# A change to a kernel

A Trainium2 kernel in Tile for eight cores. Each change is traced through the code before it is run; then its result is given, and at the end why.

## The inputs

From the reference program:

~~~python
kernel_name = 'mk_adaln_d1_jaxref_r8_bd6605'
~~~

The reference program's inputs, by name, type and shape, before any split over the cores:

~~~text
L0_attn_x: bfloat16 [1, 1024, 512]
L0_attn_in_proj_w: bfloat16 [18560, 512]
L0_attn_conv_w: bfloat16 [10240, 1, 4]
L0_attn_conv_b: bfloat16 [10240]
L0_attn_dt_bias: bfloat16 [128]
L0_attn_A_log: bfloat16 [128]
L0_attn_D: bfloat16 [128]
L0_attn_norm_w: bfloat16 [8192]
L0_attn_out_proj_w: bfloat16 [512, 8192]
L0_ffn_weight: bfloat16 [512, 512]
L0_ffn_bias: bfloat16 [512]
L0_c: bfloat16 [1, 512]
L0_wmod: bfloat16 [512, 3072]
~~~

## The kernel

This version passes the check below.

~~~python
from concourse import mybir
import concourse.bass as bass
BF = mybir.dt.bfloat16
F32 = mybir.dt.float32
ALU = mybir.AluOpType
AF = mybir.ActivationFunctionType
S = 1024
HID = 512
NCH = 8
CL = 128
HPC = 16
GROUPS = [list(range(8))]
PE_CONV = (6, 7, 8, 9)
G0 = 5
PE_CONV1 = (7,)
def input_shard_spec():
    ax = ("core_a", "core_b", "hbm")
    return {
        "L0_attn_dt_bias": (ax,),
        "L0_attn_A_log": (ax,),
        "L0_attn_D": (ax,),
        "L0_attn_norm_w": (ax,),
        "L0_attn_out_proj_w": (None, ax),
        "L0_wmod": (None, ax),
    }
def kernel(tc, ins, outs):
    nc = tc.nc
    out = outs[0]
    x = ins["L0_attn_x"]
    w_in = ins["L0_attn_in_proj_w"]
    conv_w = ins["L0_attn_conv_w"]
    conv_b = ins["L0_attn_conv_b"]
    w_out = ins["L0_attn_out_proj_w"]
    wmod = ins["L0_wmod"]
    V, A, P, T, SY = nc.vector, nc.scalar, nc.gpsimd, nc.tensor, nc.sync
    ACT_ENG, DVE_ENG = mybir.EngineType.Activation, mybir.EngineType.DVE
    pid = nc.partition_id()
    with (
        tc.sbuf_pool(name="const", bufs=1) as cp,
        tc.sbuf_pool(name="work", bufs=2) as wp,
        tc.psum_pool(name="ps", bufs=2) as pp,
    ):
        def after(inst, first):
            tc.add_manual_dep(inst.ins, first.ins.name, mybir.DependencyInfo(mybir.DependencyClass.Sync, mybir.DependencyReason.DATA), reason="load behind the gather")
        xo = cp.tile([128, HID], BF, name="xo")
        SY.dma_start(out=xo[:], in_=x[0, bass.ds(pid * 128, 128), :])
        cT = cp.tile([128, 4], BF, name="cT")
        A.dma_start(out=cT[:], in_=ins["L0_c"].rearrange("o (k p) -> p (o k)", p=128))
        wm = cp.tile([128, 4, 384], BF, name="wm")
        A.dma_start(out=wm[:], in_=wmod.rearrange("(k p) c -> p k c", p=128))
        wraw = cp.tile([128, 18, HID], BF, name="wraw")
        wdt = cp.tile([16, HID], BF, name="wdt")
        SY.dma_start(out=wraw[:, 0, :], in_=w_in[bass.ds(pid * 128 + 16384, 128), :])
        SY.dma_start(out=wraw[:, 1, :], in_=w_in[bass.ds(pid * 128 + 17408, 128), :])
        SY.dma_start(out=wdt[:], in_=w_in[bass.ds(pid * 16 + 18432, 16), :])
        for i in range(2):
            SY.dma_start(out=wraw[:, 2 + 4 * i:6 + 4 * i, :], in_=w_in[bass.ds(pid * 1024 + (8192 + 512 * i), 512), :].rearrange("(t p) d -> p t d", p=128))
        ident = cp.tile([128, 128], BF, name="ident")
        P.memset(ident[:], 1.0)
        P.affine_select(out=ident[:], in_=ident[:], pattern=[[1, 128]], compare_op=ALU.is_equal, fill=0.0, base=0, channel_multiplier=-1)
        mhalf = cp.tile([128, 8], F32, name="mhalf")
        V.memset(mhalf[:], -0.5)
        epst = cp.tile([128, 1], F32, name="epst")
        V.memset(epst[:], 1e-5)
        ones = cp.tile([128, 128], BF, name="ones")
        V.memset(ones[:], 1.0)
        A.preload_act_table_set("natural_log_exp_and_others")
        cw = cp.tile([128, 10, 4], BF, name="cw")
        cb = cp.tile([128, 10], BF, name="cb")
        dtb = cp.tile([128, HPC], BF, name="dtb")
        alog = cp.tile([128, HPC], BF, name="alog")
        P.dma_start(out=cw[:, 0:1, :], in_=conv_w[bass.ds(pid * 128 + 8192, 128), :, :].rearrange("p a k -> p a k"))
        P.dma_start(out=cw[:, 1:2, :], in_=conv_w[bass.ds(pid * 128 + 9216, 128), :, :].rearrange("p a k -> p a k"))
        P.dma_start(out=cw[:, 2:10, :], in_=conv_w[bass.ds(pid * 1024, 1024), :, :].rearrange("(t p) a k -> p t (a k)", p=128))
        SY.dma_start(out=dtb[:], in_=ins["L0_attn_dt_bias"][:].unsqueeze(0).broadcast_to([128, HPC]))
        SY.dma_start(out=alog[:], in_=ins["L0_attn_A_log"][:].unsqueeze(0).broadcast_to([128, HPC]))
        tri = cp.tile([128, 128], BF, name="tri")
        P.memset(tri[:], 1.0)
        P.affine_select(out=tri[:], in_=tri[:], pattern=[[1, 128]], compare_op=ALU.is_ge, fill=0.0, base=0, channel_multiplier=-1)
        ut = cp.tile([128, 128], BF, name="ut")
        P.memset(ut[:], 1.0)
        P.affine_select(out=ut[:], in_=ut[:], pattern=[[-1, 128]], compare_op=ALU.is_gt, fill=0.0, base=0, channel_multiplier=1)
        halo = cp.tile([128, 10, 4], BF, name="halo")
        P.memset(halo[:], 0.0)
        wT = cp.tile([128, 4, 18, 128], BF, name="wT")
        hT = cp.tile([128, NCH, 4, CL], BF, name="hT")
        modv = cp.tile([128, 8, 3], F32, name="modv")
        mod = modv[:].rearrange("p r c -> p (r c)")
        evac = [0]
        def w_tile(t, tag="tp", dve=False):
            tp = pp.tile([128, 512], BF, name="tp", tag=tag)
            for k in range(4):
                T.transpose(tp[:, k * 128:(k + 1) * 128], wraw[:, t, k * 128:(k + 1) * 128], ident[:])
            evac[0] += 1
            if dve or evac[0] % 2:
                V.tensor_copy(wT[:, :, t, :], tp[:].rearrange("p (k e) -> p k e", k=4))
            else:
                A.copy(wT[:, :, t, :], tp[:].rearrange("p (k e) -> p k e", k=4))
        with tc.manual_schedule(engines={ACT_ENG, DVE_ENG, mybir.EngineType.SP, mybir.EngineType.PE, mybir.EngineType.Pool}):
            st1 = cp.tile([128, 6], F32, name="st1")
            mv1 = cp.tile([128, 2], F32, name="mv1")
            V.bn_stats(st1[:], xo[:])
            V.bn_aggr(mv1[:], st1[:])
            ce = cp.tile([128, 4], F32, name="ce")
            A.activation(ce[:], cT[:], AF.Exp, scale=-1.0)
            lnv = cp.tile([128, 1], F32, name="lnv")
            A.activation(lnv[:], mv1[:, 1:2], AF.Ln, bias=epst[:])
            rs1 = cp.tile([128, 1], F32, name="rs1")
            A.activation(rs1[:], lnv[:], AF.Exp, scale=-0.5)
            csf = cp.tile([128, 4], F32, name="csf")
            V.tensor_scalar(ce[:], ce[:], 1.0, None, ALU.add)
            V.reciprocal(ce[:], ce[:])
            V.tensor_tensor(csf[:], cT[:], ce[:], ALU.mult)
            cs = cp.tile([128, 4, 2], BF, name="cs")
            V.tensor_copy(cs[:, :, 0], csf[:])
            V.tensor_tensor(cs[:, :, 1], csf[:], cs[:, :, 0], ALU.subtract)
            xn1 = cp.tile([128, HID], BF, name="xn1")
            V.tensor_scalar(xn1[:], xo[:], mv1[:, 0:1], rs1[:], ALU.subtract, ALU.mult)
            with tc.collective(replica_groups=GROUPS, shared_outs=[hT[:], modv[:]], sems=2) as cc:
                tp = pp.tile([128, 512], BF, name="tp", tag="tp")
                for k in range(4):
                    T.transpose(tp[:, k * 128:(k + 1) * 128], xn1[:, k * 128:(k + 1) * 128], ident[:])
                hs = cp.tile([128, 4, CL], BF, name="hs")
                hcopy = V.tensor_copy(hs[:].rearrange("p k t -> p (k t)"), tp[:])
                inc = cc.remote_dma_broadcast_einops(hT[:], hs[:], remote_sem=cc.sems[1], repeat="R p k t -> S p R k t")
                cc.wait_inc(cc.sems[1], inc, acquire=[hT[:]])
                mps = pp.tile([128, 3, 2], F32, name="mps", tag="yp")
                for v in range(3):
                    for k in range(4):
                        T.matmul(mps[:, v, :], lhsT=wm[:, k, v * 128:(v + 1) * 128], rhs=cs[:, k, :], start=(k == 0), stop=(k == 3))
                mown = cp.tile([128, 3], F32, name="mown")
                V.tensor_reduce(mown[:], mps[:], axis=mybir.AxisListType.X, op=ALU.add)
                inc = cc.remote_dma_broadcast_einops(modv[:], mown[:], remote_sem=cc.sems[0], repeat="R p v -> S p R v")
                cc.wait_inc(cc.sems[0], inc, acquire=[modv[:]])
            cwf = cp.tile([128, 10, 4], F32, name="cwf")
            P.tensor_copy(cwf[:], cw[:])
            dgw = cp.tile([128, len(PE_CONV), 4, 128], BF, name="dgw")
            for n, t in enumerate(PE_CONV):
                for q in range(4):
                    P.tensor_scalar(dgw[:, n, q, :], ident[:], cwf[:, t, q:q + 1], None, ALU.mult)
            after(SY.dma_start(out=cb[:, 0:1], in_=conv_b[bass.ds(pid * 128 + 8192, 128)].rearrange("(p a) -> p a", a=1)), hcopy)
            SY.dma_start(out=cb[:, 1:2], in_=conv_b[bass.ds(pid * 128 + 9216, 128)].rearrange("(p a) -> p a", a=1))
            SY.dma_start(out=cb[:, 2:10], in_=conv_b[bass.ds(pid * 1024, 1024)].rearrange("(t p) -> p t", p=128))
            dd = cp.tile([128, 8], BF, name="dd")
            dv = ins["L0_attn_D"][:].rearrange("(t two) -> two t", two=2)
            for i in range(2):
                after(SY.dma_start(out=dd[i * 64:(i + 1) * 64, :], in_=dv[i:i + 1, :].broadcast_to([64, 8])), hcopy)
            woraw = cp.tile([128, 4, 1024], BF, name="woraw")
            after(SY.dma_start(out=woraw[:], in_=w_out.rearrange("(t p) i -> p t i", p=128)), hcopy)
            nw = cp.tile([128, 8], BF, name="nw")
            after(SY.dma_start(out=nw[:], in_=ins["L0_attn_norm_w"][:].rearrange("(t p) -> p t", p=128)), hcopy)
            for i in range(2):
                after(SY.dma_start(out=wraw[:, 10 + 4 * i:14 + 4 * i, :], in_=w_in[bass.ds(pid * 1024 + 512 * i, 512), :].rearrange("(t p) d -> p t d", p=128)), hcopy)
            wfraw = cp.tile([128, 4, HID], BF, name="wfraw")
            after(SY.dma_start(out=wfraw[:], in_=ins["L0_ffn_weight"].rearrange("(t p) i -> p t i", p=128)), hcopy)
            fbias = cp.tile([128, 4], BF, name="fbias")
            after(SY.dma_start(out=fbias[:], in_=ins["L0_ffn_bias"][:].rearrange("(t p) -> p t", p=128)), hcopy)
            xown = [cp.tile([16 * G0, HID], BF, name="xown0"), cp.tile([128 - 16 * G0, HID], BF, name="xown1")]
            for z in range(NCH):
                g_, zz = (0, z) if z < G0 else (1, z - G0)
                after(SY.dma_start(out=xown[g_][16 * zz:16 * zz + 16, :], in_=x[0, bass.ds(pid * 16 + 128 * z, 16), :]), hcopy)
            for t in range(2):
                w_tile(t)
            wdT = cp.tile([128, 4, 16], BF, name="wdT")
            tp = pp.tile([128, 512], BF, name="tp", tag="tp")
            for k in range(4):
                T.transpose(tp[:, k * 16:(k + 1) * 16], wdt[:, k * 128:(k + 1) * 128], ident[0:16, 0:16])
            V.tensor_copy(wdT[:].rearrange("p k c -> p (k c)"), tp[:, 0:64])
            eal = cp.tile([128, HPC], F32, name="eal")
            for t in range(2, 10):
                w_tile(t, ("dp", "tp")[t % 2])
                if t == 3:
                    A.activation(eal[:], alog[:], AF.Exp)
            V.tensor_scalar(mod[:, 4:8], mod[:, 4:8], 1.0, None, ALU.add)
            for k in range(4):
                V.tensor_scalar(hT[:, 0:4, k, :], hT[:, 0:4, k, :], mod[:, 4 + k:5 + k], mod[:, k:k + 1], ALU.mult, ALU.add)
            for k in range(4):
                if k < 2:
                    mod_done = V.tensor_scalar(hT[:, 4:8, k, :], hT[:, 4:8, k, :], mod[:, 4 + k:5 + k], mod[:, k:k + 1], ALU.mult, ALU.add)
                else:
                    A.activation(hT[:, 4:8, k, :], hT[:, 4:8, k, :], AF.Identity, scale=mod[:, 4 + k:5 + k], bias=mod[:, k:k + 1])
            dps = pp.tile([128, NCH, HPC], F32, name="dps", tag="yp")
            for z in range(NCH):
                for k in range(4):
                    T.matmul(dps[:, z, :], lhsT=hT[:, z, k, :], rhs=wdT[:, k, :], start=(k == 0), stop=(k == 3))
            zt = cp.tile([128, NCH, HPC], F32, name="zt")
            V.tensor_tensor(zt[:], dps[:], dtb[:].unsqueeze(1).broadcast_to([128, NCH, HPC]), ALU.add)
            za = cp.tile([128, NCH, HPC], F32, name="za")
            A.activation(za[:], zt[:], AF.Abs)
            A.activation(za[:], za[:], AF.Exp, scale=-1.0)
            A.activation(za[:], za[:], AF.Ln, bias=1.0)
            dt = cp.tile([128, NCH, HPC], F32, name="dt")
            V.scalar_tensor_tensor(dt[:], zt[:], 0.0, za[:], ALU.max, ALU.add)
            V.tensor_scalar(dt[:], dt[:], 100.0, 0.0, ALU.min, ALU.max)
            av = cp.tile([128, NCH, HPC], BF, name="av")
            V.scalar_tensor_tensor(av[:], dt[:], -1.0, eal[:].unsqueeze(1).broadcast_to([128, NCH, HPC]), ALU.mult, ALU.mult)
        dec = cp.tile([128, 3, NCH, HPC], F32, name="dec")
        cbf = cp.tile([128, 10], F32, name="cbf")
        xs = cp.tile([128, 10, S], BF, name="xs")
        sg = cp.tile([128, 8, S], BF, name="sg")
        def in_proj_mm(t, hf):
            ps = pp.tile([128, 4, CL], F32, name="ips", tag="ip")
            for k in range(4):
                T.matmul(ps[:], lhsT=wT[:, k, t, :], rhs=hT[:, 4 * hf:4 * hf + 4, k, :], start=(k == 0), stop=(k == 3))
            return ps[:].rearrange("p a b -> p (a b)")
        def gate(j, hf, ps):
            A.activation(sg[:, j, hf * 512:(hf + 1) * 512], ps, AF.Silu)
        def conv_u(t, hf, ps):
            u = wp.tile([128, 516], BF, name="u", bufs=6)
            V.tensor_copy(u[:, 0:4], halo[:, t, :])
            A.copy(u[:, 4:516], ps)
            if hf == 0:
                V.tensor_copy(halo[:, t, :], u[:, 512:516])
            return u
        def conv_dve(t, u):
            pr = wp.tile([128, 4, 512], BF, name="pr", bufs=1)
            for q in range(4):
                V.tensor_scalar(pr[:, q, :], u[:, 1 + q:513 + q], cwf[:, t, q:q + 1], None, ALU.mult)
            V.tensor_tensor(pr[:, 0:2, :], pr[:, 0:2, :], pr[:, 2:4, :], ALU.add)
            co = wp.tile([128, 512], BF, name="co", bufs=6)
            V.tensor_tensor(co[:], pr[:, 0, :], pr[:, 1, :], ALU.add)
            return co
        def conv_pe(t, u, tag):
            ps = pp.tile([128, 512], F32, name="cps", tag=tag)
            for q in range(4):
                T.matmul(ps[:], lhsT=dgw[:, PE_CONV.index(t), q, :], rhs=u[:, 1 + q:513 + q], start=(q == 0), stop=(q == 3))
            return ps
        def conv_silu(t, hf, co):
            A.activation(xs[:, t, hf * 512:(hf + 1) * 512], co[:], AF.Silu, bias=cbf[:, t:t + 1])
        ems, ras, sv = {}, {}, {z: {} for z in range(NCH)}
        def RA(z):
            ra = wp.tile([128, HPC, 128], BF, name="ra", bufs=3)
            P.tensor_tensor(ra[:], av[:, z, :].unsqueeze(2).broadcast_to([128, HPC, 128]), tri[:].unsqueeze(1).broadcast_to([128, HPC, 128]), ALU.mult)
            ras[z] = ra
        def DF(z):
            em = wp.tile([128, HPC, 128], BF, name="em", bufs=4)
            for q in range(4):
                dp = pp.tile([128, 512], F32, name="dp", tag="dp")
                T.matmul(dp[:], lhsT=ut[:], rhs=ras[z][:, q * 4:(q + 1) * 4, :].rearrange("p h l -> p (h l)"), start=True, stop=True)
                A.activation(em[:, q * 4:(q + 1) * 4, :].rearrange("p h l -> p (h l)"), dp[:], AF.Exp)
            ems[z] = em
        def tok(z):
            return slice(z * 128, (z + 1) * 128)
        def TR(z):
            xdt = wp.tile([128, HPC, 64], BF, name="xdt")
            for q in range(2):
                tp = pp.tile([128, 512], BF, name="tp", tag="tp")
                for i in range(4):
                    T.transpose(tp[:, i * 128:(i + 1) * 128], xs[:, 2 + 4 * q + i, tok(z)], ident[:])
                V.tensor_tensor(xdt[:, 8 * q:8 * q + 8, :], tp[:].rearrange("p (h c) -> p h c", h=8), dt[:, z, 8 * q:8 * q + 8].unsqueeze(2).broadcast_to([128, 8, 64]), ALU.mult)
            sv[z]["xdt"] = xdt
            if z < NCH - 1:
                tp = pp.tile([128, 512], BF, name="tp", tag="tp")
                T.transpose(tp[:, 0:128], xs[:, 0, tok(z)], ident[:])
                btok = wp.tile([128, 128], BF, name="btok")
                V.tensor_copy(btok[:], tp[:, 0:128])
                xdec = wp.tile([128, HPC, 64], BF, name="xdec")
                P.tensor_tensor(xdec[:], xdt[:], dec[:, 0, z, :].unsqueeze(2).broadcast_to([128, HPC, 64]), ALU.mult)
                sv[z].update(btok=btok, xdec=xdec)
        def CBM(z):
            em = ems[z]
            cbp = pp.tile([128, 128], F32, name="cbp", tag="tp")
            T.matmul(cbp[:], lhsT=xs[:, 0, tok(z)], rhs=xs[:, 1, tok(z)], start=True, stop=True)
            cbm = wp.tile([128, 128], BF, name="cbm")
            V.tensor_tensor(cbm[:], cbp[:], tri[:], ALU.mult)
            V.tensor_tensor(em[:], em[:], cbm[:].unsqueeze(1).broadcast_to([128, HPC, 128]), ALU.mult)
        def YO(z):
            st_prev = sv[z - 1]["st"]
            tl = wp.tile([128, HPC, 64], BF, name="tl")
            for q in range(2):
                yo = pp.tile([128, 512], F32, name="dp", tag="dp")
                T.matmul(yo[:], lhsT=xs[:, 1, tok(z)], rhs=st_prev[:, q * 512:(q + 1) * 512], start=True, stop=True)
                V.tensor_tensor(tl[:, 8 * q:8 * q + 8, :], yo[:].rearrange("p (h c) -> p h c", h=8), dec[:, 1, z, 8 * q:8 * q + 8].unsqueeze(2).broadcast_to([128, 8, 64]), ALU.mult)
            sv[z]["tl"] = tl
        def STD(z):
            if 0 < z < NCH - 1:
                std = wp.tile([128, HPC, 64], F32, name="std", bufs=1)
                P.tensor_tensor(std[:], sv[z - 1]["st"][:].rearrange("p (h c) -> p h c", h=HPC), dec[:, 2, z, :].unsqueeze(2).broadcast_to([128, HPC, 64]), ALU.mult)
                sv[z]["std"] = std
        def SP(z):
            if z == NCH - 1:
                return
            st = wp.tile([128, 1024], BF, name="st")
            for q in range(2):
                sp = pp.tile([128, 512], F32, name="dp", tag="dp")
                T.matmul(sp[:], lhsT=sv[z]["btok"][:], rhs=sv[z]["xdec"][:, 8 * q:8 * q + 8, :].rearrange("p h c -> p (h c)"), start=True, stop=True)
                if z > 0:
                    V.tensor_tensor(st[:, q * 512:(q + 1) * 512], sv[z]["std"][:, 8 * q:8 * q + 8, :].rearrange("p h c -> p (h c)"), sp[:], ALU.add)
                else:
                    V.tensor_copy(st[:, q * 512:(q + 1) * 512], sp[:])
            sv[z]["st"] = st
        def C(z):
            em, xdt, tl = ems[z], sv[z]["xdt"], sv[z].get("tl")
            g = wp.tile([128, 8, 128], BF, name="g")
            yps = [pp.tile([128, 4, 128], F32, name="yp", tag="yp") for q in range(2)]
            for q in range(2):
                for i in range(4):
                    T.matmul(yps[q][:, i, :], lhsT=diagD[:, 4 * q + i, :], rhs=xs[:, 2 + 4 * q + i, tok(z)], start=(i == 0), stop=False)
            if tl is not None:
                for j in range(8):
                    T.matmul(yps[j // 4][:, j % 4, :], lhsT=tl[:, 2 * j:2 * j + 2, :].rearrange("p h c -> p (h c)"), rhs=ident[:], start=False, stop=False)
            for q in range(2):
                for h in range(8):
                    i, e = h // 2, h % 2
                    T.matmul(yps[q][64 * e:64 * e + 64, i, :], lhsT=xdt[:, 8 * q + h, :], rhs=em[:, 8 * q + h, :], start=False, stop=(h >= 6))
                V.tensor_tensor(g[:, 4 * q:4 * q + 4, :], yps[q][:], sg[:, 4 * q:4 * q + 4, tok(z)], ALU.mult)
            sv[z]["g"] = g
        def SQ(z):
            g2 = wp.tile([128, 8, 128], BF, name="g2", bufs=1)
            n = 2 if z == NCH - 1 else 1
            for q in range(n):
                sl = slice(8 // n * q, 8 // n * (q + 1))
                A.activation(g2[:, sl, :], sv[z]["g"][:, sl, :], AF.Square)
            sv[z]["g2"] = g2
        def OP(z):
            op = pp.tile([128, 512], F32, name="op", tag="ip")
            for j in range(8):
                T.matmul(op[:], lhsT=sv[z]["g"][:, j, :], rhs=woT[:, j, :], start=(j == 0), stop=(j == 7))
            sv[z]["op"] = op
        def SS(z):
            ssq = pp.tile([128, 1], F32, name="ssq", tag="tp")
            for j in range(8):
                T.matmul(ssq[:], lhsT=sv[z]["g2"][:, j, :], rhs=ones[:, 0:1], start=(j == 0), stop=(j == 7))
            vs = wp.tile([128, 1], F32, name="vs")
            rs = wp.tile([128, 1], F32, name="rs")
            if z < 3:
                V.tensor_scalar(vs[:], ssq[:], 1.0 / 1024, 1e-5, ALU.mult, ALU.add)
                P.tensor_tensor(rs[:], vs[:], mhalf[:, 0:1], ALU.pow)
            else:
                A.activation(vs[:], ssq[:], AF.Ln, scale=1.0 / 1024, bias=epst[:])
                A.activation(rs[:], vs[:], AF.Exp, scale=-0.5)
            A.activation(send[:, z, :], sv[z]["op"][:], AF.Copy, scale=rs[:])
        woT = cp.tile([128, 8, HID], BF, name="woT")
        nwf = cp.tile([128, 8], F32, name="nwf")
        ddf = cp.tile([128, 8], F32, name="ddf")
        diagD = cp.tile([128, 8, 128], BF, name="diagD")
        gg = cp.tile([128, 2, 4], F32, name="gg")
        gsg = cp.tile([128, 4], F32, name="gsg")
        with tc.manual_schedule(engines={ACT_ENG, DVE_ENG, mybir.EngineType.PE, mybir.EngineType.Pool}):
            us, cos = {}, {}
            sps = pp.tile([128, 3, 128], F32, name="sps", tag="yp")
            for t in range(10):
                us[t] = conv_u(t, 0, in_proj_mm(t, 0))
                if t == 1:
                    for i, l in enumerate((ut, tri, ones)):
                        T.matmul(sps[:, i, :], lhsT=l[:], rhs=av[:].rearrange("p z h -> p (z h)"), start=True, stop=True)
                    A.activation(dec[:].rearrange("p a z h -> p a (z h)"), sps[:], AF.Exp)
                    RA(0)
                    RA(1)
                    RA(2)
                if t not in PE_CONV:
                    cos[t] = conv_dve(t, us[t])
                if t == 7:
                    DF(0)
            V.tensor_copy(cbf[:], cb[:])
            P.tensor_copy(ddf[:], dd[:])
            for j in range(8):
                P.tensor_scalar(diagD[:, j, :], ident[:], ddf[:, j:j + 1], None, ALU.mult)
            P.tensor_copy(nwf[:], nw[:])
            P.tensor_scalar(mod[:, 16:20], mod[:, 16:20], 1.0, None, ALU.add)
            for i, v in enumerate((2, 5)):
                mv = mod[:, 4 * v:4 * v + 4]
                V.tensor_scalar(gg[:, i, :], mv, -1.0, None, ALU.mult)
                V.tensor_tensor(gg[:, i, :], gg[:, i, :], mv, ALU.max)
                V.tensor_scalar(gg[:, i, :], gg[:, i, :], 0.25, None, ALU.max)
                V.tensor_scalar(gsg[:], mv, 0.0, 2.0, ALU.is_ge, ALU.mult)
                V.tensor_scalar(gsg[:], gsg[:], -1.0, None, ALU.add)
                V.tensor_tensor(gg[:, i, :], gg[:, i, :], gsg[:], ALU.mult)
            DF(1)
            w = 10
            for t in (0, 1, 6, 2, 7, 3, 8, 4, 9, 5):
                if t in PE_CONV:
                    cos[t] = conv_pe(t, us[t], "yp")
                    for i in range(2):
                        w_tile(w, dve=True)
                        w += 1
                conv_silu(t, 0, cos[t])
            pend = []
            def flush(n):
                while len(pend) > n:
                    conv_silu(*pend.pop(0))
            def ev(kind, t, ps):
                if kind == "x":
                    u1 = conv_u(t, 1, ps)
                    pend.append((t, 1, conv_pe(t, u1, "dp") if t in PE_CONV1 else conv_dve(t, u1)))
                else:
                    gate(t, 0 if kind == "h" else 1, ps)
            def mm(kind, t):
                return in_proj_mm(t if kind == "x" else 10 + t, 0 if kind == "h" else 1)
            def do(*items):
                for kind, t in items:
                    ev(kind, t, mm(kind, t))
                    flush(2)
            do(("h", 0), ("h", 1))
            TR(0)
            CBM(0)
            do(("h", 2), ("h", 3))
            for o in range(4):
                A.activation(wfraw[:, o, :], wfraw[:, o, :], AF.Sign)
            for o in range(4):
                V.tensor_scalar(woraw[:, o, :], woraw[:, o, :], gg[:, 0, o:o + 1], None, ALU.mult)
            do(("x", 0), ("h", 4))
            SP(0)
            do(("h", 5))
            for j in range(8):
                tp = pp.tile([128, 512], BF, name="tp", tag="tp")
                for o in range(4):
                    T.transpose(tp[:, o * 128:(o + 1) * 128], woraw[:, o, j * 128:(j + 1) * 128], ident[:])
                V.tensor_scalar(woT[:, j, :], tp[:], nwf[:, j:j + 1], None, ALU.mult)
                if j == 3:
                    do(("h", 6))
            do(("x", 1), ("h", 7))
            RA(3)
            RA(4)
            send = cp.tile([128, NCH, HID], BF, name="send", tag="wraw")
            wfT = cp.tile([128, 4, HID], BF, name="wfT")
            diagb = cp.tile([128, 4, 128], BF, name="diagb")
            sel = cp.tile([128, 176], BF, name="sel")
            for z in range(4):
                C(z)
                STD(z + 1)
                TR(z + 1)
                YO(z + 1)
                SQ(z)
                if z == 0:
                    do(("x", 2), ("g", 0))
                    CBM(1)
                    do(("g", 1))
                    OP(0)
                    SS(0)
                    do(("x", 3), ("g", 2))
                    SP(1)
                    do(("x", 4))
                elif z == 1:
                    flush(0)
                    DF(2)
                    OP(1)
                    DF(3)
                    CBM(2)
                    p0 = mm("x", 5)
                    DF(4)
                    RA(5)
                    SS(1)
                    ev("x", 5, p0)
                    SP(2)
                    do(("x", 6), ("g", 3), ("g", 4))
                elif z == 2:
                    do(("x", 7), ("g", 5))
                    CBM(3)
                    OP(2)
                    do(("x", 8))
                    SS(2)
                    do(("g", 6), ("x", 9))
                    SP(3)
                    do(("g", 7))
                    flush(0)
                    RA(6)
                else:
                    CBM(4)
                    A.preload_act_table_set("natural_log_exp_and_others")
                    DF(5)
                    OP(3)
                    RA(7)
                    for o in range(4):
                        V.tensor_scalar(wfraw[:, o, :], wfraw[:, o, :], gg[:, 1, o:o + 1], None, ALU.mult)
                    SS(3)
                    SP(4)
            recv = cp.tile([128, NCH, HID], BF, name="recv", tag="woraw")
            fin = cp.tile([16 * G0, NCH, HID], BF, name="fin", tag="wT")
            fin1 = cp.tile([128 - 16 * G0, NCH, HID], BF, name="fin1", tag="hT")
            def ffn_weights():
                for i in range(4):
                    tp = pp.tile([128, 512], BF, name="tp", tag="tp")
                    for o in range(4):
                        T.transpose(tp[:, o * 128:(o + 1) * 128], wfraw[:, o, i * 128:(i + 1) * 128], ident[:])
                    A.copy(wfT[:, i, :], tp[:])
            def ffn_bias():
                sbs = cp.tile([128, 4, 2], BF, name="sbs")
                V.tensor_copy(sbs[:, :, 0], mod[:, 12:16])
                V.tensor_tensor(sbs[:, :, 1], mod[:, 12:16], sbs[:, :, 0], ALU.subtract)
                bps = pp.tile([128, 4, 2], F32, name="bps", tag="tp")
                for o in range(4):
                    for i in range(4):
                        T.matmul(bps[:, o, :], lhsT=wfT[:, i, o * 128:(o + 1) * 128], rhs=sbs[:, i, :], start=(i == 0), stop=(i == 3))
                gbb = cp.tile([128, 4], F32, name="gbb")
                bsum = cp.tile([128, 4], F32, name="bsum")
                V.tensor_reduce(bsum[:], bps[:], axis=mybir.AxisListType.X, op=ALU.add)
                V.tensor_tensor(gbb[:], gg[:, 1, :], fbias[:], ALU.mult)
                V.tensor_tensor(gbb[:], gbb[:], bsum[:], ALU.add)
                for o in range(4):
                    V.tensor_scalar(diagb[:, o, :], ident[:], gbb[:, o:o + 1], None, ALU.mult)
                for i in range(4):
                    V.tensor_scalar(wfT[:, i, :], wfT[:, i, :], mod[:, 16 + i:17 + i], None, ALU.mult)
                V.memset(sel[:], 0.0)
                with nc.allow_low_precision("one-hot"):
                    V.tensor_reduce(sel[:, 80:96], ident[:].rearrange("p (r t) -> p t r", t=16), axis=mybir.AxisListType.X, op=ALU.add)
            def exchange(i, z0, G, cc):
                inc = cc.remote_dma_broadcast_einops(recv[:, z0:z0 + G, :], send[:, z0:z0 + G, :], remote_sem=cc.sems[2 * i], rearrange="R (S t) z F -> S (R t) z F", sizes={"t": 16})
                cc.wait_inc(cc.sems[2 * i], inc, acquire=[recv[:, z0:z0 + G, :]])
            def finish(i, z0, G, cc):
                M = 16 * G
                fo = (fin, fin1)[i]
                fp = pp.tile([M, 512], F32, name="fp", tag="yp")
                T.matmul(fp[:], lhsT=ones[:, 0:M], rhs=diagb[:].rearrange("p o c -> p (o c)"), start=True, stop=False)
                acc = pp.tile([M, 512], F32, name="acc", tag="ip")
                T.matmul(acc[:], lhsT=ident[0:M, 0:M], rhs=xown[i][:], start=True, stop=False)
                for zz in range(G):
                    T.matmul(acc[:], lhsT=sel[:, 80 - 16 * zz:80 - 16 * zz + M], rhs=recv[:, z0 + zz, :], start=False, stop=(zz == G - 1))
                st2 = wp.tile([M, 6], F32, name="st2")
                mv2 = wp.tile([M, 2], F32, name="mv2")
                V.bn_stats(st2[:], acc[:])
                V.bn_aggr(mv2[:], st2[:])
                lv2 = wp.tile([M, 1], F32, name="lv2")
                rs2 = wp.tile([M, 1], F32, name="rs2")
                A.activation(lv2[:], mv2[:, 1:2], AF.Ln, bias=epst[0:M, :])
                A.activation(rs2[:], lv2[:], AF.Exp, scale=-0.5)
                x2 = wp.tile([M, HID], F32, name="x2", tag=("x2", "pr")[i], bufs=1)
                xn2 = wp.tile([M, HID], BF, name="xn2", tag=("xn2", "u")[i], bufs=(1, 6)[i])
                V.tensor_scalar(xn2[:], acc[:], mv2[:, 0:1], rs2[:], ALU.subtract, ALU.mult)
                A.copy(x2[:], acc[:])
                h2 = wp.tile([128, 4, M], BF, name="h2", tag=("h2", "u")[i], bufs=(1, 6)[i])
                tp = pp.tile([128, 4, M], BF, name="tp", tag="tp")
                for k in range(4):
                    T.transpose(tp[:, k, :], xn2[:, k * 128:(k + 1) * 128], ident[0:M, 0:M])
                V.tensor_copy(h2[:], tp[:])
                for k in range(4):
                    T.matmul(fp[:], lhsT=h2[:, k, :], rhs=wfT[:, k, :], start=False, stop=(k == 3))
                res = wp.tile([M, HID], BF, name="res", tag=("res", "u")[i], bufs=(1, 6)[i])
                V.tensor_tensor(res[:], fp[:], x2[:], ALU.add)
                inc = cc.remote_dma_broadcast_einops(fo[:], res[:], remote_sem=cc.sems[2 * i + 1], repeat="R p f -> S p R f")
                cc.wait_inc(cc.sems[2 * i + 1], inc, acquire=[fo[:]])
                for zz in range(G):
                    q = (SY, A)[zz % 2] if i == 1 else SY
                    q.dma_start(out=out[0, (z0 + zz) * 128:(z0 + zz + 1) * 128, :].rearrange("(r t) f -> t r f", t=16), in_=fo[16 * zz:16 * zz + 16, :, :])
            with tc.collective(replica_groups=GROUPS, shared_outs=[recv[:], fin[:], fin1[:]], sems=4) as cc:
                for z in range(4, 8):
                    C(z)
                    if z < 7:
                        STD(z + 1)
                        TR(z + 1)
                        YO(z + 1)
                        SQ(z)
                        CBM(z + 1)
                        OP(z)
                        if z < 6:
                            DF(z + 2)
                        SS(z)
                        SP(z + 1)
                    else:
                        SQ(z)
                        OP(z)
                        SS(z)
                    if z == 4:
                        exchange(0, 0, G0, cc)
                        ffn_weights()
                    if z == 5:
                        ffn_bias()
                    if z == 6:
                        finish(0, 0, G0, cc)
                exchange(1, G0, NCH - G0, cc)
                finish(1, G0, NCH - G0, cc)
~~~

## The check

Each version is built for the chip and then run in the instruction-level simulator with its race detector on. The run must end, and the outputs must be finite and agree with the reference within bounds. A version can fail by a data race, a semaphore race, a deadlock, NaN or inf, wrong values, a read of memory that it has not written, or a refusal by the build. The simulator fills memory that was never written with NaN and refuses most reads of bytes that still belong to an earlier tile. Tile gives a tile its slot at its first write; tiles of one tag take their slots in the order in which the code first writes them, while other ready work may be reordered; a deadlock over slots is found when the kernel is built.

## Change 1, to the kernel above

~~~diff
--- before.py
+++ after.py
@@ -249,7 +249,9 @@
                     T.transpose(tp[:, i * 128:(i + 1) * 128], xs[:, 2 + 4 * q + i, tok(z)], ident[:])
                 V.tensor_tensor(xdt[:, 8 * q:8 * q + 8, :], tp[:].rearrange("p (h c) -> p h c", h=8), dt[:, z, 8 * q:8 * q + 8].unsqueeze(2).broadcast_to([128, 8, 64]), ALU.mult)
             sv[z]["xdt"] = xdt
+        def TB(z):
             if z < NCH - 1:
+                xdt = sv[z]["xdt"]
                 tp = pp.tile([128, 512], BF, name="tp", tag="tp")
                 T.transpose(tp[:, 0:128], xs[:, 0, tok(z)], ident[:])
                 btok = wp.tile([128, 128], BF, name="btok")
@@ -289,9 +291,8 @@
                 else:
                     V.tensor_copy(st[:, q * 512:(q + 1) * 512], sp[:])
             sv[z]["st"] = st
-        def C(z):
-            em, xdt, tl = ems[z], sv[z]["xdt"], sv[z].get("tl")
-            g = wp.tile([128, 8, 128], BF, name="g")
+        def CD(z):
+            tl = sv[z].get("tl")
             yps = [pp.tile([128, 4, 128], F32, name="yp", tag="yp") for q in range(2)]
             for q in range(2):
                 for i in range(4):
@@ -299,6 +300,10 @@
             if tl is not None:
                 for j in range(8):
                     T.matmul(yps[j // 4][:, j % 4, :], lhsT=tl[:, 2 * j:2 * j + 2, :].rearrange("p h c -> p (h c)"), rhs=ident[:], start=False, stop=False)
+            sv[z]["yps"] = yps
+        def CY(z):
+            em, xdt, yps = ems[z], sv[z]["xdt"], sv[z]["yps"]
+            g = wp.tile([128, 8, 128], BF, name="g")
             for q in range(2):
                 for h in range(8):
                     i, e = h // 2, h % 2
@@ -313,7 +318,7 @@
                 A.activation(g2[:, sl, :], sv[z]["g"][:, sl, :], AF.Square)
             sv[z]["g2"] = g2
         def OP(z):
-            op = pp.tile([128, 512], F32, name="op", tag="ip")
+            op = pp.tile([128, 512], F32, name="op", tag="yp" if z < 4 else "ip")
             for j in range(8):
                 T.matmul(op[:], lhsT=sv[z]["g"][:, j, :], rhs=woT[:, j, :], start=(j == 0), stop=(j == 7))
             sv[z]["op"] = op
@@ -366,7 +371,10 @@
                 V.tensor_scalar(gsg[:], mv, 0.0, 2.0, ALU.is_ge, ALU.mult)
                 V.tensor_scalar(gsg[:], gsg[:], -1.0, None, ALU.add)
                 V.tensor_tensor(gg[:, i, :], gg[:, i, :], gsg[:], ALU.mult)
+            RA(3)
             DF(1)
+            for o in range(4):
+                V.tensor_scalar(woraw[:, o, :], woraw[:, o, :], gg[:, 0, o:o + 1], None, ALU.mult)
             w = 10
             for t in (0, 1, 6, 2, 7, 3, 8, 4, 9, 5):
                 if t in PE_CONV:
@@ -375,14 +383,19 @@
                         w_tile(w, dve=True)
                         w += 1
                 conv_silu(t, 0, cos[t])
-            pend = []
+            RA(4)
+            pend, ut_ = [], []
             def flush(n):
                 while len(pend) > n:
                     conv_silu(*pend.pop(0))
+            def convs(n=9):
+                while ut_ and n:
+                    t, u1 = ut_.pop(0)
+                    pend.append((t, 1, conv_pe(t, u1, "dp") if t in PE_CONV1 else conv_dve(t, u1)))
+                    n -= 1
             def ev(kind, t, ps):
                 if kind == "x":
-                    u1 = conv_u(t, 1, ps)
-                    pend.append((t, 1, conv_pe(t, u1, "dp") if t in PE_CONV1 else conv_dve(t, u1)))
+                    ut_.append((t, conv_u(t, 1, ps)))
                 else:
                     gate(t, 0 if kind == "h" else 1, ps)
             def mm(kind, t):
@@ -390,81 +403,79 @@
             def do(*items):
                 for kind, t in items:
                     ev(kind, t, mm(kind, t))
-                    flush(2)
-            do(("h", 0), ("h", 1))
+            def wo(js):
+                for j in js:
+                    tp = pp.tile([128, 512], BF, name="tp", tag="tp")
+                    for o in range(4):
+                        T.transpose(tp[:, o * 128:(o + 1) * 128], woraw[:, o, j * 128:(j + 1) * 128], ident[:])
+                    V.tensor_scalar(woT[:, j, :], tp[:], nwf[:, j:j + 1], None, ALU.mult)
+            do(("h", 0))
             TR(0)
+            do(("h", 1))
+            TB(0)
             CBM(0)
             do(("h", 2), ("h", 3))
             for o in range(4):
                 A.activation(wfraw[:, o, :], wfraw[:, o, :], AF.Sign)
-            for o in range(4):
-                V.tensor_scalar(woraw[:, o, :], woraw[:, o, :], gg[:, 0, o:o + 1], None, ALU.mult)
-            do(("x", 0), ("h", 4))
+            wo(range(4))
+            do(("h", 4), ("x", 0))
             SP(0)
             do(("h", 5))
-            for j in range(8):
-                tp = pp.tile([128, 512], BF, name="tp", tag="tp")
-                for o in range(4):
-                    T.transpose(tp[:, o * 128:(o + 1) * 128], woraw[:, o, j * 128:(j + 1) * 128], ident[:])
-                V.tensor_scalar(woT[:, j, :], tp[:], nwf[:, j:j + 1], None, ALU.mult)
-                if j == 3:
-                    do(("h", 6))
-            do(("x", 1), ("h", 7))
-            RA(3)
-            RA(4)
+            wo(range(4, 8))
+            do(("h", 6), ("x", 1))
+            convs()
+            do(("h", 7))
+            CD(0)
             send = cp.tile([128, NCH, HID], BF, name="send", tag="wraw")
             wfT = cp.tile([128, 4, HID], BF, name="wfT")
             diagb = cp.tile([128, 4, 128], BF, name="diagb")
             sel = cp.tile([128, 176], BF, name="sel")
             for z in range(4):
-                C(z)
+                CY(z)
+                items = [
+                    [("x", 2), ("g", 0), ("x", 3), ("g", 1), ("x", 4), ("g", 2)],
+                    [("x", 5), ("g", 3), ("x", 6), ("g", 4)],
+                    [("x", 7), ("x", 8), ("g", 5), ("x", 9), ("g", 6), ("g", 7)],
+                    [],
+                ][z]
+                do(*items[0:2])
+                YO(z + 1)
                 STD(z + 1)
                 TR(z + 1)
-                YO(z + 1)
+                flush(0)
+                convs(1)
                 SQ(z)
-                if z == 0:
-                    do(("x", 2), ("g", 0))
-                    CBM(1)
-                    do(("g", 1))
-                    OP(0)
-                    SS(0)
-                    do(("x", 3), ("g", 2))
-                    SP(1)
-                    do(("x", 4))
-                elif z == 1:
-                    flush(0)
+                if z == 1:
                     DF(2)
-                    OP(1)
+                do(*items[2:3])
+                TB(z + 1)
+                CBM(z + 1)
+                flush(0)
+                convs(1)
+                OP(z)
+                do(*items[3:4])
+                if z == 1:
                     DF(3)
-                    CBM(2)
-                    p0 = mm("x", 5)
-                    DF(4)
-                    RA(5)
-                    SS(1)
-                    ev("x", 5, p0)
-                    SP(2)
-                    do(("x", 6), ("g", 3), ("g", 4))
-                elif z == 2:
-                    do(("x", 7), ("g", 5))
-                    CBM(3)
-                    OP(2)
-                    do(("x", 8))
-                    SS(2)
-                    do(("g", 6), ("x", 9))
-                    SP(3)
-                    do(("g", 7))
-                    flush(0)
-                    RA(6)
-                else:
-                    CBM(4)
+                if z == 3:
                     A.preload_act_table_set("natural_log_exp_and_others")
                     DF(5)
-                    OP(3)
                     RA(7)
                     for o in range(4):
                         V.tensor_scalar(wfraw[:, o, :], wfraw[:, o, :], gg[:, 1, o:o + 1], None, ALU.mult)
-                    SS(3)
-                    SP(4)
+                SP(z + 1)
+                flush(0)
+                convs()
+                do(*items[4:5])
+                SS(z)
+                if z == 1:
+                    DF(4)
+                    RA(5)
+                do(*items[5:])
+                convs()
+                if z == 2:
+                    flush(0)
+                    RA(6)
+                CD(z + 1)
             recv = cp.tile([128, NCH, HID], BF, name="recv", tag="woraw")
             fin = cp.tile([16 * G0, NCH, HID], BF, name="fin", tag="wT")
             fin1 = cp.tile([128 - 16 * G0, NCH, HID], BF, name="fin1", tag="hT")
@@ -500,7 +511,7 @@
             def finish(i, z0, G, cc):
                 M = 16 * G
                 fo = (fin, fin1)[i]
-                fp = pp.tile([M, 512], F32, name="fp", tag="yp")
+                fp = pp.tile([M, 512], F32, name="fp", tag="dp")
                 T.matmul(fp[:], lhsT=ones[:, 0:M], rhs=diagb[:].rearrange("p o c -> p (o c)"), start=True, stop=False)
                 acc = pp.tile([M, 512], F32, name="acc", tag="ip")
                 T.matmul(acc[:], lhsT=ident[0:M, 0:M], rhs=xown[i][:], start=True, stop=False)
@@ -534,14 +545,16 @@
                     q.dma_start(out=out[0, (z0 + zz) * 128:(z0 + zz + 1) * 128, :].rearrange("(r t) f -> t r f", t=16), in_=fo[16 * zz:16 * zz + 16, :, :])
             with tc.collective(replica_groups=GROUPS, shared_outs=[recv[:], fin[:], fin1[:]], sems=4) as cc:
                 for z in range(4, 8):
-                    C(z)
+                    CY(z)
                     if z < 7:
+                        YO(z + 1)
                         STD(z + 1)
                         TR(z + 1)
-                        YO(z + 1)
                         SQ(z)
+                        OP(z)
+                        TB(z + 1)
                         CBM(z + 1)
-                        OP(z)
+                        CD(z + 1)
                         if z < 6:
                             DF(z + 2)
                         SS(z)
~~~

### Trace

1. Hunks in order.
   - `TR` is split. New `TB(z)` holds the B transpose, `btok` and `xdec` (tag tp).
   - `C` is split into `CD` (D and tl matmuls, tag yp, tiles stored in `sv[z]["yps"]`) and `CY` (xdt/em matmuls, `g`).
   - `OP` takes tag yp for z < 4, else ip.
   - `RA(3)` goes before `DF(1)`. The woraw scaling goes before the first-half conv loop, and `RA(4)` after that loop.
   - `ut_` and `convs(n)` defer the second-half convs. `do` no longer flushes. `wo(js)` replaces the inline woT loop.
   - The z = 0..3 loop is rebuilt around `items`, with `CD(z + 1)` at its end.
   - `fp` moves from tag yp to tag dp.
   - The z = 4..7 loop becomes CY, YO, STD, TR, SQ, OP, TB, CBM, CD, DF, SS, SP.

2. Names and first reads. `TB` takes `xdt = sv[z]["xdt"]`, set by `TR(z)`. Each `TB(z+1)` follows `TR(z+1)`, and `TB(0)` follows `TR(0)`. `CY` reads `sv[z]["yps"]`. `CD(0)` precedes the loop, `CD(1)`..`CD(4)` end the trips z = 0..3, and `CD(5)`..`CD(7)` sit in trips 4..6. All eight keys exist. `ut_` does not overwrite the triangle tile `ut`, which `DF` still uses.

3. Tag yp, two slots. Could `op` or a `CD` pair wait on a release that stands later in an engine's order?
   - `CD(0)` takes both slots; nothing else asks for yp before `CY(0)`.
   - In `CY(0)` the two V multiplies into `g` are the last reads of the pair. `OP(0)` comes later and takes one freed slot.
   - `SS(0)` reads it with `A.activation(send[:, z, :], sv[z]["op"][:], ...)`, and only then does `CD(1)` claim two slots.
   - Trip 3 has the same order: OP(3), SS(3), CD(4).
   - From z = 4 `op` is in ip, which matters because `CD(z+1)` is written before `SS(z)`. With op in ip, `CD(5)` needs only the pair that `CY(4)` has released. The `z < 4` bound matches the switch exactly.

4. `fp`. At z = 6 `CD(7)` already holds both yp slots, so a yp `fp` would wait for `CY(7)`, which is later on PE. `fp` is now dp. The last earlier dp tiles, from `YO(7)`, `DF(7)` and `SP(6)`, are read by their own calls. No dp tile is requested in z = 7, and `finish(1)` takes the second slot. The shape [80, 512] fp32 is 2048 bytes, one bank.

5. Tag ip. context aside, each `ips` is read at once, by `A.copy(u...)` or the Silu gate. `op` for z ≥ 4 is read in `SS(z)`, before the next `OP`. `acc` at z = 6 comes after `SS(6)`. Two slots suffice.

6. Open accumulation groups. `CD` leaves banks partly summed while other work runs. `start=(i == 0)` clears the whole bank × quadrants, later columns overwrite, and `CY` adds with `start=False`. The Trainium skill says, on its PSUM page, that only TensorE instructions change the written-bits and that a first matmul clears only its own bank. The two banks belong to `yps` until `CY` reads them, so the matmuls between strike other banks. The sums survive.

7. Does every conv and gate run before its consumer?
   - Before the loop: x0 and x1 go to `ut_`, and `convs()` turns both into pend.
   - z = 0: x2, g0; flush x0, x1; conv x2; x3; flush x2; conv x3; g1; flush x3; x4; g2; `convs()` on x4.
   - z = 1: x5, g3; flush x4; conv x5; x6; flush x5; conv x6; g4; flush x6.
   - z = 2: x7, x8; conv x7; g5; flush x7; conv x8; x9; flush x8; conv x9; g6; g7; the closing `flush(0)` does x9.
   - Trip 3 then reads xs tokens 512..639 in `YO(4)`, `TR(4)` and `CBM(4)`. All ten half-1 rows are written by then, and gates 0..7 are complete before `CY(4)`. The eight h gates are written before `CY(0)`.

8. Conv buffers. In the second half `ut_` holds at most two u tiles (x7, x8 or x8, x9), against six slots. pend holds at most two co tiles, against six. The x7 conv takes a dp bank from `convs(1)` until the next `flush(0)`. Between them in trip 2 come SQ, g5, TB and CBM, and none uses dp (`DF(2)` is only for z = 1). No wait arises there.

9. ra, three slots, and em, four. `RA(3)` needs ra[0], read by `DF(0)`, which was written at t == 7. `RA(4)` needs ra[1], read by `DF(1)` before the conv loop. `RA(5)` needs ra[2] (`DF(2)`, earlier in trip 1), `RA(6)` needs ra[3] (`DF(3)`) and `RA(7)` needs ra[4] (`DF(4)`). em[4] reuses em[0] after `CY(0)`; em[5] in trip 3 reuses em[1] after `CY(1)`; em[6] and em[7] follow `CY(2)` and `CY(3)`. `CBM(2)` follows `DF(2)` in trip 1, `CBM(5)` follows `DF(5)`, and `CBM(6)` follows `DF(6)` from trip 4.

10. State chain.
    - `YO(z+1)` reads st[z]: `SP(0)` precedes the loop, `SP(z+1)` ends each update.
    - `SP(z+1)` needs std, btok and xdec of z+1; `STD` and `TB` are earlier in the trip.
    - std has one slot. `STD(z+1)` is after `SP(z)`, its previous reader.
    - st has two: `SP(z+1)` replaces st[z-1], whose readers `YO(z)` and `STD(z)` ran a trip earlier.
    - For z+1 = 7, `TB`, `STD` and `SP` skip, while `YO(7)` has st[6] from trip 5.
    - xdt[z+1] replaces xdt[z-1], read last by `CY(z-1)` and `TB(z-1)`. tl, g and the one g2 (read by `SS(z-1)` before `SQ(z)`) have the same margin.

11. Moved woraw scaling. Is `gg` ready, and is the load waited for? `gg[:, 0]` is finished just above. The load was queued with `after(..., hcopy)` long before, and Tile orders V after it; V can stall, but of V's work the load depends only on an earlier copy. `wo(range(4))` and `wo(range(4, 8))` fill all eight woT blocks before `OP(0)`, and `nwf` is written by Pool before both. `recv`, tag woraw, is first used by the collective that names it in `shared_outs`, after those reads. `send`, tag wraw, follows the last `w_tile`.

12. Semaphores. `exchange(0)` still follows `SS(4)`, so send[0..4] are written. `finish` keeps its `cc.sems` indices. No increment or wait changes.

13. Weighing. New operands keep their engines and memories; Pool touches no PSUM. The riskiest place is yp, held across trips by `CD(z+1)` while `op` also uses it. It closes with `SS(z)` before `CD(z + 1)` for z < 4 and `"yp" if z < 4 else "ip"` after, with `fp` in dp. No fault was found, so the version should pass.

Verdict before the run: it passes the check (chance of passing: 90 in 100).

### Result

The version passed the check.

## Why change 1 passed

A near version deadlocked:

~~~text
concourse.bass_interp.DeadlockException: Deadlock detected!
Tile fp_1882 (needed by I-1883, InstMatmult from kernel.py::515) is waiting for a slot of tag 'yp' of pool 'ps' (bufs=2); all of that tag's slots are held by yp_1850, yp_1851.
If the tiles on a line above must be live at the same time, raise bufs= for their tag or give some of them another tag.
Core 0, ins I-1885, InstMatmult from kernel.py::517 deadlocked waiting for instruction I-1883, InstMatmult from kernel.py::515 to start in instruction I-1885
Core 0, ins I-1886, InstMatmult from kernel.py::519 deadlocked waiting for instruction I-1885, InstMatmult from kernel.py::517 to start in instruction I-1886
[cut]
~~~

From that version to this one:

~~~diff
--- before.py
+++ after.py
@@ -512,5 +512,5 @@
                 M = 16 * G
                 fo = (fin, fin1)[i]
-                fp = pp.tile([M, 512], F32, name="fp", tag="yp")
+                fp = pp.tile([M, 512], F32, name="fp", tag="dp")
                 T.matmul(fp[:], lhsT=ones[:, 0:M], rhs=diagb[:].rearrange("p o c -> p (o c)"), start=True, stop=False)
                 acc = pp.tile([M, 512], F32, name="acc", tag="ip")
~~~

In this version `CD(z + 1)` opens the two 'yp' banks of the next chunk one trip early, and `CY(z + 1)` reads them out. At z = 6, `CD(7)` takes both slots, then `finish(0, 0, G0, cc)` runs, and only after it `CY(7)` multiplies them by `sg` into `g`. Any 'yp' request inside `finish(0)` would wait on a release written later. The line that avoids this is `fp = pp.tile([M, 512], F32, name="fp", tag="dp")`.

The near version differs in that tag alone. Its message names `fp_1882` (needed by I-1883) waiting for tag 'yp', bufs=2, both held by `yp_1850` and `yp_1851`: by the code, the `CD(7)` pair. I-1885 and I-1886 then wait behind I-1883. `CY(7)`'s matmuls come still later on the in-order PE, so the slots could never be released.

With 'dp', the last tiles of `YO(7)` are read into `tl` within that call, and z = 7 asks for no dp tile. The earlier kernel could keep `fp` in 'yp', because `C(7)` asked for its pair only after `finish(0)` and read it in the same call.

For z >= 4, `tag="yp" if z < 4 else "ip"` keeps `op` out of the same tag. The rule comes from the code and the message: two slots, each released here only after its tile's last read, in the order that `manual_schedule` pins.

The trace in hindsight. The forecast was right. Step 4 decided it: `CD(7)` holds both yp slots across `finish(0)`, `CY(7)` comes later on PE, and dp is free. The near run's message confirms the two held yp slots and the waiting `fp`; the place of `CY(7)` and the free dp slot are read from the code. Step 3's op order also fits the code. One false example: step 8 says `ut_` holds "(x7, x8 or x8, x9)". In trip 2 `convs(1)` takes x8 out before `do` issues x9, as step 7 lists; the pairs held together are x0, x1 and x7, x8. The maximum of two stands. The pass settles the build's slot order and the simulator's checks of the moved convs, `RA` calls and woraw scaling; the chip was not run.

To carry over. When a PSUM tile's fill is moved ahead of its reader, list every request for that tag written between the two, including rare calls such as `finish(0)`, and check that a slot remains for each.
